# A change to a kernel

A Trainium2 kernel in Tile. Each change is traced through the code before it is run; then its result is given, and at the end why.

## The kernel

This version passes the check below.

~~~python
import itertools
from contextlib import ExitStack
import numpy as np
import concourse.bass as bass
import concourse.tile as tile
from concourse import mybir
from concourse._compat import with_exitstack
F32 = mybir.dt.float32
I32 = mybir.dt.int32
U32 = mybir.dt.uint32
AF = mybir.ActivationFunctionType
ALU = mybir.AluOpType
AX = mybir.AxisListType
PSUM = bass.MemoryType.PSUM
P = 128
D = 512
KC = D // P
DK = 128
NG = 8
NH = 4
NP = 2 * NH
SUB = 32
LEVELS = [64, 32, 16, 8, 4, 2, 1]
INNER = [16, 8, 4, 2, 1]
NF = len(LEVELS) + 1
TB = 256
CPB = TB // P
FF = 352
NFC = (FF + P - 1) // P
NE = 6
L2_EPS = 1e-6
LN_EPS = 1e-5
RMS_EPS = 1e-5
URGENT = 600
XR = 3
WE = 3
SCALE = DK ** -0.5
def _constants():
    m = np.arange(P)[:, None]
    t = np.arange(P)[None, :]
    parts = {}
    parts["ident"] = m == t
    spans = []
    for half in LEVELS:
        mid = t // (2 * half) * (2 * half) + half
        later = (m >= mid) & (m <= t)
        earlier = (m > t) & (m < mid)
        spans.append(np.where(t >= mid, later, earlier))
    spans.append(m <= t)
    parts["spans"] = np.concatenate(spans, 1)
    parts["after"] = m > t
    i = np.arange(SUB)[None, :]
    j = m % SUB
    for half in INNER:
        keep = (j // (2 * half) == i // (2 * half)) & (j // half % 2 == 0) & (i // half % 2 == 1)
        parts[f"keep{half}"] = keep[:, i[0] // half % 2 == 1]
    parts["eye"] = j == i
    for half in INNER:
        lower = (j // (2 * half) == i // (2 * half)) & (j // half % 2 == 1) & (i // half % 2 == 0)
        parts[f"lower{half}"] = lower[:, i[0] // half % 2 == 0]
    parts["down"] = np.ones((P, 1)) * (8 - np.arange(8))[None, :]
    at, n = {}, 0
    for k, v in parts.items():
        at[k] = (n, n + v.shape[1])
        n += v.shape[1]
    return np.concatenate([np.asarray(v, np.float32) for v in parts.values()], 1), at
CONSTS, AT = _constants()
@with_exitstack
def layer_kernel(
    ctx: ExitStack,
    tc: tile.TileContext,
    x: bass.AP,
    Wq: bass.AP,
    Wk: bass.AP,
    Wv: bass.AP,
    conv: bass.AP,
    Wf1: bass.AP,
    Wf2: bass.AP,
    Wb: bass.AP,
    A_log: bass.AP,
    dt_bias: bass.AP,
    Wg: bass.AP,
    bg: bass.AP,
    norm_w: bass.AP,
    Wo: bass.AP,
    gate_WT: bass.AP,
    W1: bass.AP,
    b1: bass.AP,
    W2: bass.AP,
    b2: bass.AP,
    consts: bass.AP,
    out: bass.AP,
):
    nc = tc.nc
    B, T, _ = x.shape
    H = Wq.shape[1] // DK
    NCH = T // P
    NHG = H // NH
    NBLK = T // TB
    cp = ctx.enter_context(tc.tile_pool(name="cp", bufs=1))
    wp = ctx.enter_context(tc.tile_pool(name="wp", bufs=1))
    bp = ctx.enter_context(tc.tile_pool(name="bp", bufs=1))
    kp = ctx.enter_context(tc.tile_pool(name="kp", bufs=2))
    sp = ctx.enter_context(tc.tile_pool(name="sp", bufs=2))
    dp = ctx.enter_context(tc.tile_pool(name="dp", bufs=2, space=bass.MemoryType.DRAM))
    pc = ctx.enter_context(tc.tile_pool(name="pc", bufs=3, space=PSUM))
    pf_ = ctx.enter_context(tc.tile_pool(name="pf", bufs=5, space=PSUM))
    def chain_bank(name, shape):
        return pc.tile(shape, F32, tag="chain", name=name)
    def front_bank(name, shape):
        return pf_.tile(shape, F32, tag="front", name=name)
    bank = front_bank
    def later_half(ap, half, k=1):
        return ap.rearrange("p s (n two z) -> p s n two z", two=2, z=half)[:, :, :, k, :]
    def early_half(ap, half):
        return later_half(ap, half, 0)
    cst = cp.tile([P, CONSTS.shape[1]], F32, tag="cst", name="cst")
    nc.sync.dma_start(cst, consts)
    def const(k):
        return cst[:, AT[k][0] : AT[k][1]]
    ident = const("ident")
    spans = const("spans")
    keeps = {half: const(f"keep{half}").bitcast(U32) for half in INNER}
    lowers = {half: const(f"lower{half}").bitcast(U32) for half in INNER[:-1]}
    eye = const("eye").bitcast(U32)
    eyef = const("eye")
    after = const("after")
    down = const("down")
    wb_sb = cp.tile([P, KC, H], F32, tag="wb", name="wb_sb")
    nc.sync.dma_start(wb_sb, Wb.rearrange("(kc p) n -> p kc n", p=P))
    wf1_sb = cp.tile([P, KC, DK], F32, tag="wf1", name="wf1_sb")
    nc.sync.dma_start(wf1_sb, Wf1.rearrange("(kc p) n -> p kc n", p=P))
    wf2_sb = cp.tile([P, H * NG], F32, tag="wf2", name="wf2_sb")
    nc.sync.dma_start(wf2_sb, Wf2)
    conv_sb = cp.tile([P, H, 3, 4], F32, tag="conv", name="conv_sb")
    nc.sync.dma_start(conv_sb, conv)
    dtb_sb = cp.tile([P, H * NG], F32, tag="dtb", name="dtb_sb")
    nc.sync.dma_start(dtb_sb, dt_bias.partition_broadcast(P))
    nega = cp.tile([P, H], F32, tag="nega", name="nega")
    nc.sync.dma_start(nega, A_log.partition_broadcast(P))
    nw_sb = cp.tile([P, 1], F32, tag="nw", name="nw_sb")
    nc.sync.dma_start(nw_sb, norm_w.rearrange("(p o) -> p o", o=1))
    b1_sb = cp.tile([P, NFC, NE], F32, tag="b1", name="b1_sb")
    nc.sync.dma_start(b1_sb, b1)
    gw_sb = cp.tile([P, KC, NE], F32, tag="gw", name="gw_sb")
    nc.sync.dma_start(gw_sb, gate_WT.rearrange("(kc p) n -> p kc n", p=P))
    b2_sb = cp.tile([NE, D], F32, tag="b2", name="b2_sb")
    nc.sync.dma_start(b2_sb, b2)
    nhalf = cp.tile([P, NH], F32, tag="nhalf", name="nhalf")
    nc.gpsimd.memset(nhalf, -0.5)
    phalf = cp.tile([P, NH], F32, tag="half", name="half")
    nc.gpsimd.memset(phalf, 0.5)
    zeroed = {}
    for nm, n_, shape in (
        ("aq", 3, [P, NH, P]), ("pairs", 2, [P, 2, NH, SUB]), ("XT", 1, [P, NP, P]), ("X", 1, [P, NP, P // 2]),
    ):
        zeroed[nm] = [cp.tile(shape, F32, tag=f"{nm}{i}", name=f"{nm}_{i}") for i in range(n_)]
        for t_ in zeroed[nm]:
            nc.gpsimd.memset(t_, 0.0)
    steps = {half: cp.tile([P, NP, SUB], F32, tag=f"step{half}", name=f"step{half}") for half in INNER[:-1]}
    for half in INNER[:-1]:
        nc.gpsimd.tensor_copy(steps[half], eyef[:, None, :].to_broadcast([P, NP, SUB]))
    first = cp.tile([P, NP, SUB], F32, tag="first", name="first")
    nc.gpsimd.tensor_copy(first, eyef[:, None, :].to_broadcast([P, NP, SUB]))
    nc.scalar.activation(nega, nega, AF.Exp)
    nc.vector.tensor_scalar(nega, nega, -1.0, None, ALU.mult)
    NU = NHG * NCH
    GW = H * NG
    seqs = {}
    def normed_rows(src, dst, who):
        st = sp.tile([P, 6], F32, tag="st", name=f"st_{who}")
        mv = sp.tile([P, 2], F32, tag="mv", name=f"mv_{who}")
        nc.vector.bn_stats(st, src)
        nc.vector.bn_aggr(mv, st)
        rstd = sp.tile([P, 1], F32, tag="rstd", name=f"rstd_{who}")
        nc.gpsimd.tensor_scalar(rstd, mv[:, 1:2], LN_EPS, None, ALU.add)
        nc.gpsimd.tensor_tensor(rstd, rstd, nhalf[:, :1], ALU.pow)
        nc.vector.tensor_scalar(dst, src, mv[:, 0:1], rstd[:, 0:1], ALU.subtract, ALU.mult)
    def transposed(xn, dst, who):
        pt = bank(f"pt_{who}", [P, KC, P])
        for kc in range(KC):
            nc.tensor.transpose(pt[:, kc, :], xn[:, kc * P : (kc + 1) * P], ident)
        nc.scalar.copy(dst, pt)
    def norms(b, j):
        if j == 0:
            seqs[b] = {
                "hT": {},
                "beta": bp.tile([P, NCH, H], F32, tag="beta", name=f"beta_{b}", bufs=2),
                "fg": dp.tile([NCH, NHG, NG, NH], F32, tag="fg", name=f"fg_{b}"),
                "fd": dp.tile([NCH, GW, NF * P], F32, tag="fd", name=f"fd_{b}"),
                "fe": dp.tile([NCH, P, GW], F32, tag="fe", name=f"fe_{b}"),
                "x1": dp.tile([NCH, P, D], F32, tag="x1", name=f"x1_{b}"),
                "xT": dp.tile([NCH, P, D], F32, tag="xT", name=f"xT_{b}"),
            }
        Q = seqs[b]
        xns = []
        for cc in range(CPB):
            c = j * CPB + cc
            xl = sp.tile([P, D], F32, tag="xr", name=f"xl_{b}_{c}", bufs=XR)
            nc.sync.dma_start(xl, x[b, c * P : (c + 1) * P, :])
            xn = sp.tile([P, D], F32, tag="xn", name=f"xn_{b}_{c}", bufs=3)
            normed_rows(xl, xn, f"a{b}_{c}")
            xns.append(xn)
        yield
        Q["hT"][j] = bp.tile([P, KC, TB], F32, tag="hT", name=f"hT_{b}_{j}", bufs=NBLK)
        for cc in range(CPB):
            transposed(xns[cc], Q["hT"][j][:, :, cc * P : (cc + 1) * P], f"a{b}_{j * CPB + cc}")
            yield
    def decays(b, j):
        Q = seqs[b]
        hT = Q["hT"][j]
        w_ = f"{b}_{j}"
        pf = bank(f"pf_{w_}", [P, TB])
        for kc in range(KC):
            nc.tensor.matmul(pf, wf1_sb[:, kc, :], hT[:, kc, :], start=(kc == 0), stop=(kc == KC - 1))
            if kc == 1:
                yield
        f1T = sp.tile([P, TB], F32, tag="xs", name=f"f1T_{w_}")
        nc.scalar.copy(f1T, pf)
        yield
        pbeta = bank(f"pbeta_{w_}", [P, CPB, H])
        for cc in range(CPB):
            for kc in range(KC):
                nc.tensor.matmul(
                    pbeta[:, cc, :], hT[:, kc, cc * P : (cc + 1) * P], wb_sb[:, kc, :],
                    start=(kc == 0), stop=(kc == KC - 1),
                )
            if cc + 1 < CPB:
                yield
        beta = Q["beta"][:, j * CPB : (j + 1) * CPB, :]
        nc.scalar.activation(beta, pbeta, AF.Exp, scale=-1.0)
        nc.vector.tensor_scalar(beta, beta, 1.0, None, ALU.add)
        nc.vector.reciprocal(beta, beta)
        yield
        gs = sp.tile([P, CPB, GW], F32, tag="gs", name=f"gs_{w_}", bufs=1)
        pg = bank(f"pg_{w_}", [P, CPB, GW])
        for cc in range(CPB):
            nc.tensor.matmul(
                pg[:, cc, :], f1T[:, cc * P : (cc + 1) * P], wf2_sb, start=True, stop=True,
            )
        nc.vector.tensor_add(gs, pg, dtb_sb[:, None, :].to_broadcast([P, CPB, GW]))
        u = sp.tile([P, CPB, GW], F32, tag="xs", name=f"u_{w_}")
        w = sp.tile([P, CPB, GW], F32, tag="xs", name=f"w_{w_}")
        nc.scalar.activation(u, gs, AF.Abs)
        nc.scalar.activation(u, u, AF.Exp, scale=-1.0)
        nc.vector.tensor_scalar(w, u, 1.0, None, ALU.add)
        nc.vector.scalar_tensor_tensor(u, w, -1.0, u, ALU.add, ALU.subtract)
        nc.scalar.activation(w, w, AF.Ln)
        nc.vector.tensor_sub(w, w, u)
        nc.vector.scalar_tensor_tensor(gs, gs, 0.0, w, ALU.max, ALU.add)
        gv = gs.rearrange("p c (h g) -> p (c h) g", g=NG)
        for cc in range(CPB):
            gv = gs[:, cc, :].rearrange("p (h g) -> p h g", g=NG)
            nc.gpsimd.tensor_tensor(gv, gv, nega[:, :, None].to_broadcast([P, H, NG]), ALU.mult)
        Q["gs"] = gs
        yield
    def factors_of(b, j):
        Q = seqs[b]
        gs = Q["gs"]
        for cc in range(CPB):
            c = j * CPB + cc
            for f0 in range(0, NF, 4):
                px = bank(f"px_{b}_{c}_{f0}", [P, 4, P])
                nc.tensor.matmul(
                    px[:GW].rearrange("p l t -> p (l t)"), gs[:, cc, :], spans[:, f0 * P : (f0 + 4) * P],
                    start=True, stop=True,
                )
                xs = sp.tile([P, 4, P], F32, tag="xs", name=f"xs_{b}_{c}_{f0}")
                nc.scalar.activation(xs[:GW], px[:GW], AF.Exp)
                nc.sync.dma_start(
                    Q["fd"][c][:, f0 * P : (f0 + 4) * P], xs[:GW].rearrange("p l t -> p (l t)")
                )
                if f0 + 4 >= NF:
                    fgx = sp.tile([P, 1], F32, tag="fgx", name=f"fgx_{b}_{c}", bufs=4)
                    nc.scalar.activation(fgx[:GW], px[:GW, NF - 1 - f0, P - 1 :], AF.Exp)
                    for hg in range(NHG):
                        r = slice(hg * NH * NG, (hg + 1) * NH * NG)
                        nc.sync.dma_start(Q["fg"][c, hg].rearrange("g (h o) -> h g o", o=1), fgx[r, :])
                yield
        pe = bank(f"pe_{b}_{j}", [P, CPB, GW])
        for cc in range(CPB):
            nc.tensor.matmul(pe[:, cc, :], after, gs[:, cc, :], start=True, stop=True)
        xe = sp.tile([P, CPB, GW], F32, tag="xs", name=f"xe_{b}_{j}")
        nc.scalar.activation(xe, pe, AF.Exp)
        nc.sync.dma_start(Q["fe"][j * CPB : (j + 1) * CPB].rearrange("c p n -> p c n"), xe)
        yield
    weights = {}
    carries = {}
    blocks = {}
    fronts = {}
    def load_projections(b, hg):
        cols = slice(hg * NH * DK, (hg + 1) * NH * DK)
        for nm, src in (("wq", Wq), ("wk", Wk), ("wv", Wv)):
            t_ = wp.tile([P, KC, NH * DK], F32, tag=nm, name=f"{nm}_{b}_{hg}")
            nc.sync.dma_start(t_, src.rearrange("(kc p) n -> p kc n", p=P)[:, :, cols])
            weights[nm] = t_
    def load_gates(b, hg):
        cols = slice(hg * NH * DK, (hg + 1) * NH * DK)
        weights["wg"] = wp.tile([P, KC, NH * DK], F32, tag="wg", name=f"wg_{b}_{hg}")
        nc.sync.dma_start(weights["wg"], Wg.rearrange("(kc p) n -> p kc n", p=P)[:, :, cols])
        weights["bg"] = wp.tile([P, NH * DK], F32, tag="bg", name=f"bg_{b}_{hg}")
        nc.sync.dma_start(weights["bg"], bg[cols].partition_broadcast(P))
    def load_output(b, hg):
        weights["wo"] = wp.tile([P, NH, D], F32, tag="wo", name=f"wo_{b}_{hg}")
        nc.sync.dma_start(
            weights["wo"], Wo.rearrange("(h p) n -> p h n", p=P)[:, hg * NH : (hg + 1) * NH, :]
        )
    def project(b, hg, blk, heads):
        h0 = hg * NH
        w_ = f"{b}_{hg}_{blk}"
        if heads[0] == 0:
            if blk == 0:
                load_projections(b, hg)
                carries[b, hg, 0] = bp.tile([P, NH, 3, 3], F32, tag="carry", name=f"carry_{w_}", bufs=2)
                nc.gpsimd.memset(carries[b, hg, 0], 0.0)
            if blk + 1 < NBLK:
                carries[b, hg, blk + 1] = bp.tile(
                    [P, NH, 3, 3], F32, tag="carry", name=f"carry_{w_}_n", bufs=2
                )
            blocks[b, hg, blk] = []
        pair = kp.tile([P, 2, 3, TB], F32, tag="qkv", name=f"qkv_{w_}_{heads[0]}", bufs=3)
        blocks[b, hg, blk].append(pair)
        for hh, h in enumerate(heads):
            z = kp.tile([P, 3, TB + 3], F32, tag="z", name=f"z_{w_}_{h}")
            cv = pair[:, hh]
            nc.scalar.copy(z[:, :, 0:3], carries[b, hg, blk][:, h, :, :])
            taps = conv_sb[:, h0 + h, :, :]
            for ss_ in ((0, 1), (2,)):
                pz = front_bank(f"pz_{w_}_{h}_{ss_[0]}", [P, len(ss_), TB])
                for s in ss_:
                    for kc in range(KC):
                        nc.tensor.matmul(
                            pz[:, s - ss_[0], :], weights["w" + "qkv"[s]][:, kc, h * DK : (h + 1) * DK],
                            seqs[b]["hT"][blk][:, kc, :],
                            start=(kc == 0), stop=(kc == KC - 1),
                        )
                        if kc == 1:
                            yield
                    if s == ss_[-1]:
                        nc.scalar.copy(z[:, ss_[0] : ss_[-1] + 1, 3:], pz)
                        for s_ in ss_:
                            nc.scalar.activation(cv[:, s_, :], z[:, s_, 0:TB], AF.Copy, scale=taps[:, s_, 0:1])
                    yield
            if blk + 1 < NBLK:
                nc.scalar.copy(carries[b, hg, blk + 1][:, h, :, :], z[:, :, TB:])
            for k in range(1, 4):
                for s in range(3):
                    nc.vector.scalar_tensor_tensor(
                        cv[:, s, :], z[:, s, k : k + TB], taps[:, s, k : k + 1], cv[:, s, :],
                        ALU.mult, ALU.add,
                    )
            nc.scalar.activation(cv, cv, AF.Silu)
    def front(b, hg, j):
        halves = {}, {}
        one, two = (unit(b, hg, 2 * j + i, halves[i]) for i in range(2))
        one["factors"](0)
        one["factors"](1)
        yield
        one["scaled"](0)
        yield
        two["factors"](0)
        U = {
            SUB // 2: sp.tile([P, NP, SUB], F32, tag="U16", name=f"U16_{b}_{hg}_{j}", bufs=1),
            SUB: sp.tile([P, NP, SUB], F32, tag="U32", name=f"U32_{b}_{hg}_{j}", bufs=1),
            P // 2: sp.tile([P, NP, P // 2], F32, tag="U64", name=f"U64_{b}_{hg}_{j}", bufs=1),
        }
        triangles[b, hg, j] = U
        for k, t_ in U.items():
            for i in range(2):
                halves[i][k] = t_[:, i * NH : (i + 1) * NH]
        one["products"](0)
        one["scaled"](1)
        yield
        one["norms"]()
        two["factors"](1)
        yield
        one["products"](1)
        one["placed"]()
        yield
        one["values"]()
        yield
        two["scaled"](0)
        yield
        two["norms"]()
        yield
        two["products"](0)
        two["scaled"](1)
        yield
        two["products"](1)
        two["placed"]()
        yield
        two["values"]()
        fronted.add((b, hg, j))
        yield
    triangles = {}
    fronted = set()
    def unit(b, hg, c, U):
        h0 = hg * NH
        w_ = f"{b}_{hg}_{c}"
        B_ = blocks[b, hg, c // CPB]
        cb = c % CPB
        tok = slice(cb * P, (cb + 1) * P)
        def head(h):
            return B_[h // 2][:, h % 2]
        eg = sp.tile([P, NH], F32, tag="eg", name=f"eg_{w_}", bufs=4)
        n_ = (b * NHG + hg) * NCH + c
        aq = zeroed["aq"][n_ % 3]
        pairs = zeroed["pairs"][n_ % 2]
        small = {
            nm: sp.tile([P, NH], F32, tag=nm, name=f"{nm}_{w_}", bufs=4) for nm in ("ssk", "ssq", "nk", "gam")
        }
        gam = small["gam"]
        fe = sp.tile([P, NH, NG], F32, tag="fe", name=f"fe_{w_}")
        fx, kx = {}, {}
        def factors(p):
            fx[p] = sp.tile([P, 2, NF, P], F32, tag="fx", name=f"fx_{w_}_{p}")
            for hh in range(2):
                g0 = (h0 + p * 2 + hh) * NG
                nc.sync.dma_start(
                    fx[p][:, hh].rearrange("p l t -> p (l t)"),
                    seqs[b]["fd"][c, None, g0 : g0 + NG, :].to_broadcast([DK // NG, NG, NF * P]),
                )
            if p == 1:
                nc.sync.dma_start(eg, seqs[b]["fg"][c, hg, None, :, :].to_broadcast([DK // NG, NG, NH]))
                nc.sync.dma_start(
                    fe.rearrange("p h g -> p (h g)"), seqs[b]["fe"][c, :, h0 * NG : (h0 + NH) * NG]
                )
        def scaled(p):
            if p == 0:
                made["kq2"] = sp.tile([P, NH, 2, P], F32, tag="kq2", name=f"kq2_{w_}", bufs=3)
            kq2 = made["kq2"]
            qk = B_[p][:, :, :, tok]
            q, k = qk[:, :, 0, :], qk[:, :, 1, :]
            f_ = fx[p]
            nl = len(LEVELS)
            kx[p] = []
            for l0, l1 in ((0, 3), (3, nl)):
                n = l1 - l0
                kt = sp.tile([P, n, 2, 2, P], F32, tag=f"kx{l0}", name=f"kx_{w_}_{p}_{l0}", bufs=1)
                for l in range(l0, l1):
                    kx[p].append(kt[:, l - l0])
                for l in range(l0, l1):
                    half = LEVELS[l]
                    nc.vector.tensor_mul(
                        later_half(kx[p][l][:, 0], half), later_half(q, half), later_half(f_[:, :, l, :], half)
                    )
                last = l1 == nl
                n -= last
                for hh in range(2):
                    nc.vector.tensor_mul(
                        kt[:, :n, 1, hh, :], k[:, hh, None, :].to_broadcast([P, n, P]),
                        f_[:, hh, l0 : l0 + n, :],
                    )
                if last:
                    nc.vector.tensor_mul(
                        later_half(kx[p][nl - 1][:, 1], 1), later_half(k, 1), later_half(f_[:, :, nl - 1, :], 1)
                    )
            for hh in range(2):
                nc.vector.tensor_mul(
                    kq2[:, 2 * p + hh, :, :], qk[:, hh, 0:2, :], f_[:, hh, nl, None, :].to_broadcast([P, 2, P])
                )
        pl = {}
        def products(p):
            if p == 0:
                pl["in"] = front_bank(f"pin_{w_}", [P, 4, 2, NH, SUB // 2])
                pl["mid"] = front_bank(f"pmid_{w_}", [P, 512])
                pl["out"] = front_bank(f"pout_{w_}", [P, NH, 2, P // 2])
            one = pl["mid"][:, 0 : NH * SUB].rearrange("p (s h i) -> p s h i", s=2, h=NH)
            dg = pl["mid"][:, NH * SUB : 2 * NH * SUB].rearrange("p (h i) -> p h i", h=NH)
            mid = pl["mid"][:, 2 * NH * SUB :].rearrange("p (s h i) -> p s h i", s=2, h=NH)
            pl["views"] = one, dg, mid
            work = {a: [] for a in range(0, P, SUB)}
            for hh in range(2):
                h = 2 * p + hh
                k = [t_[:, :, hh, :] for t_ in kx[p]]
                for a in work:
                    r = slice(a, a + SUB)
                    t_ = slice(cb * P + a, cb * P + a + SUB)
                    if a < P // 2:
                        work[a].append((pl["out"][r, h, :, :], k[0][:, 1, r], k[0][:, :, P // 2 :]))
                    if a % (2 * SUB) == 0:
                        work[a].append((mid[r, :, h, :], k[1][:, 1, r], k[1][:, :, a + SUB : a + 2 * SUB]))
                    for l in range(2, len(LEVELS)):
                        half = LEVELS[l]
                        out = pl["in"][r, l - 2, :, h, :] if half > 1 else one[r, :, h, :]
                        work[a].append((
                            out.rearrange("p s (n z) -> p s n z", z=half),
                            k[l][:, 1, r] if half > 1 else head(h)[:, 1, t_],
                            later_half(k[l][:, :, r], half),
                        ))
                    work[a].append((dg[r, h, :], head(h)[:, 1, t_], head(h)[:, 0, t_]))
            spent = {a: 0 for a in work}
            while any(work.values()):
                a = min((a for a in work if work[a]), key=lambda a: spent[a])
                o, l_, r_ = work[a].pop(0)
                spent[a] += int(np.prod(o.shape[1:]))
                nc.tensor.matmul(o, l_, r_, start=True, stop=True, tile_position=(0, a))
        def placed():
            one, dg, mid = pl["views"]
            flat = pairs.rearrange("p s h i -> p (s h) i")
            nc.vector.copy_predicated(
                flat[:, :NH, :], eye[:, None, :].to_broadcast([P, NH, SUB]), dg
            )
            for l, half in enumerate(INNER):
                src = pl["in"][:, l] if half > 1 else one
                nc.vector.copy_predicated(
                    later_half(flat, half),
                    keeps[half][:, None, :].to_broadcast([P, 2 * NH, SUB // 2]).rearrange(
                        "p s (n z) -> p s n z", z=half
                    ),
                    src.rearrange("p s h (n z) -> p (s h) n z", z=half),
                )
            h64 = P // 2
            nc.scalar.copy(aq[:h64, :, h64:], pl["out"][:h64, :, 0, :])
            nc.vector.scalar_tensor_tensor(
                U[SUB // 2], pairs[:, 1, :, :], -1.0, gam[:, :, None].to_broadcast([P, NH, SUB]),
                ALU.mult, ALU.mult,
            )
            nc.vector.scalar_tensor_tensor(
                U[h64][:h64], pl["out"][:h64, :, 1, :], -1.0, gam[:h64, :, None].to_broadcast([h64, NH, h64]),
                ALU.mult, ALU.mult,
            )
            for a in range(0, P, SUB):
                r = slice(a, a + SUB)
                g = gam[r, :, None].to_broadcast([SUB, NH, SUB])
                nc.scalar.copy(aq[r, :, r], pairs[r, 0, :, :])
                if a % (2 * SUB) == 0:
                    nx = slice(a + SUB, a + 2 * SUB)
                    nc.scalar.copy(aq[r, :, nx], mid[r, 0, :, :])
                    nc.vector.scalar_tensor_tensor(U[SUB][r], mid[r, 1, :, :], -1.0, g, ALU.mult, ALU.mult)
        def turned(s):
            pt = chain_bank(f"pt{s}_{w_}", [P, NH, DK])
            for h in range(NH):
                nc.tensor.transpose(pt[:, h, :], head(h)[:, s, tok], ident)
            return pt
        def squares(pt, ss):
            junk = sp.tile([P, DK], F32, tag="y2", name=f"{ss}2_{w_}", bufs=1)
            for h in range(NH):
                nc.scalar.activation(junk, pt[:, h, :], AF.Square, accum_out=small[ss][:, h : h + 1])
        def norms():
            kht = made["kht"] = sp.tile([P, NH, DK], F32, tag="kht", name=f"kht_{w_}", bufs=3)
            pk = turned(1)
            squares(pk, "ssk")
            nc.vector.tensor_mul(
                kht.rearrange("p h (d g) -> p h d g", g=NG), pk.rearrange("p h (d g) -> p h d g", g=NG),
                fe[:, :, None, :].to_broadcast([P, NH, DK // NG, NG]),
            )
            nc.vector.tensor_scalar(small["ssk"], small["ssk"], L2_EPS, None, ALU.add)
            nc.gpsimd.tensor_tensor(small["nk"], small["ssk"], phalf, ALU.pow)
            nc.vector.reciprocal(small["gam"], small["ssk"])
            nc.vector.tensor_mul(small["gam"], small["gam"], seqs[b]["beta"][:, c, h0 : h0 + NH])
            pq = turned(0)
            squares(pq, "ssq")
            nc.vector.tensor_scalar(
                small["ssq"], small["ssq"], L2_EPS, RMS_EPS / SCALE ** 2, ALU.add, ALU.mult
            )
        def values():
            pv = turned(2)
            vt = made["vt"] = sp.tile([P, NH, DK], F32, tag="vt", name=f"vt_{w_}")
            nc.vector.tensor_mul(vt, pv, small["nk"][:, :, None].to_broadcast([P, NH, DK]))
        made = fronts[b, hg, c] = {"eg": eg, "aq": aq, "gam": small["gam"], "eq": small["ssq"]}
        return {
            "factors": factors, "scaled": scaled, "products": products, "norms": norms,
            "values": values, "placed": placed,
        }
    def gate(b, hg, c):
        w_ = f"{b}_{hg}_{c}"
        if c == 0:
            load_gates(b, hg)
        hT = seqs[b]["hT"][c // CPB]
        pgt = front_bank(f"pgt_{w_}", [P, NH * DK])
        for kc in range(KC):
            nc.tensor.matmul(
                pgt, hT[:, kc, c % CPB * P : (c % CPB + 1) * P], weights["wg"][:, kc, :],
                start=(kc == 0), stop=(kc == KC - 1),
            )
            if kc + 1 < KC:
                yield
        gt = sp.tile([P, NH, DK], F32, tag="gt", name=f"gt_{w_}")
        gtf = gt.rearrange("p h v -> p (h v)")
        nc.vector.tensor_add(gtf, pgt, weights["bg"])
        nc.scalar.activation(gtf, gtf, AF.Silu)
        opened[b, hg, c] = gt
        yield
    state = {}
    opened = {}
    inverses = {}
    outputs = {}
    def inverse(b, hg, j):
        w_ = f"{b}_{hg}_{j}"
        U = triangles.pop((b, hg, j))
        quads = range(0, P, SUB)
        xt = sp.tile([P, NP, SUB], F32, tag="xt32", name=f"xt32_{w_}", bufs=1)
        xn = sp.tile([P, NP, SUB], F32, tag="xn32", name=f"xn32_{w_}", bufs=1)
        nc.vector.copy_predicated(
            later_half(first, 1),
            keeps[1][:, None, :].to_broadcast([P, NP, SUB // 2]).rearrange("p s (n z) -> p s n z", z=1),
            later_half(U[SUB // 2], 1),
        )
        nc.vector.transpose(xn, first)
        for half in reversed(INNER[:-1]):
            pn = chain_bank(f"pn_{w_}_{half}", [P, NP, SUB // 2])
            for h in range(NP):
                for a in quads:
                    r = slice(a, a + SUB)
                    nc.tensor.matmul(
                        pn[r, h : h + 1, :].rearrange("p s (n z) -> p s n z", z=half), U[SUB // 2][r, h, :],
                        early_half(xn[r, h : h + 1, :], half), start=True, stop=True, tile_position=(a, a),
                    )
            Q = steps[half]
            nc.vector.copy_predicated(
                early_half(Q, half),
                lowers[half][:, None, :].to_broadcast([P, NP, SUB // 2]).rearrange(
                    "p s (n z) -> p s n z", z=half
                ),
                pn.rearrange("p s (n z) -> p s n z", z=half),
            )
            yield
            xt_ = first if half == 2 else xt
            px = chain_bank(f"pxx_{w_}_{half}", [P, NP, SUB // 2])
            for h in range(NP):
                for a in quads:
                    r = slice(a, a + SUB)
                    nc.tensor.matmul(
                        px[r, h : h + 1, :].rearrange("p s (n z) -> p s n z", z=half), xt_[r, h, :],
                        early_half(Q[r, h : h + 1, :], half), start=True, stop=True, tile_position=(a, a),
                    )
            nc.scalar.copy(early_half(xn, half), px.rearrange("p s (n z) -> p s n z", z=half))
            nc.vector.transpose(xt, xn)
            yield
        xx = xt, xn
        XT = zeroed["XT"][0]
        X = zeroed["X"][0]
        h64 = P // 2
        for a in quads:
            r = slice(a, a + SUB)
            nc.gpsimd.tensor_copy(XT[r, :, r], xx[0][r])
            if a < h64:
                nc.gpsimd.tensor_copy(X[r, :, r], xx[1][r])
        pn = chain_bank(f"pn_{w_}_{SUB}", [P, NP, SUB])
        n32 = sp.tile([P, NP, SUB], F32, tag="n32", name=f"n32_{w_}", bufs=1)
        pairs_ = [(slice(a, a + SUB), slice(a + SUB, a + 2 * SUB), a) for a in (0, h64)]
        for h in range(NP):
            for r, nx, a in pairs_:
                nc.tensor.matmul(
                    pn[nx, h, :], U[SUB][r, h, :], xx[1][r, h, :], start=True, stop=True,
                    tile_position=(a, a + SUB),
                )
        for r, nx, a in pairs_:
            nc.scalar.copy(n32[nx], pn[nx])
        yield
        po = chain_bank(f"po32_{w_}", [P, NP, SUB])
        px = chain_bank(f"px32_{w_}", [P, NP, SUB])
        for h in range(NP):
            for r, nx, a in pairs_:
                nc.tensor.matmul(
                    po[r, h, :], n32[nx, h, :], xx[0][nx, h, :], start=True, stop=True,
                    tile_position=(a + SUB, a),
                )
            r, nx, a = pairs_[0]
            nc.tensor.matmul(
                px[nx, h, :], xx[0][nx, h, :], n32[nx, h, :], start=True, stop=True,
                tile_position=(SUB, SUB),
            )
        r, nx, a = pairs_[0]
        nc.scalar.copy(X[nx, :, r], px[nx])
        for r, nx, a in pairs_:
            nc.scalar.copy(XT[r, :, nx], po[r])
        yield
        pn = chain_bank(f"pn_{w_}_{h64}", [P, NP, h64])
        n64 = sp.tile([P, NP, h64], F32, tag="n64", name=f"n64_{w_}", bufs=1)
        for h in range(NP):
            nc.tensor.matmul(
                pn[h64:, h, :], U[h64][:h64, h, :], X[:h64, h, :], start=True, stop=True,
                tile_position=(0, h64),
            )
        nc.scalar.copy(n64[h64:], pn[h64:])
        yield
        po = chain_bank(f"po64_{w_}", [P, NP, h64])
        for h in range(NP):
            nc.tensor.matmul(
                po[:h64, h, :], n64[h64:, h, :], XT[h64:, h, h64:], start=True, stop=True,
                tile_position=(h64, 0),
            )
        nc.scalar.copy(XT[:h64, :, h64:], po[:h64])
        inverses[b, hg, j] = XT
        yield
    def chain(b, hg, c):
        w_ = f"{b}_{hg}_{c}"
        made = fronts.pop((b, hg, c))
        kq2, kht, eg, aq, vt, gam, eq = (made[k] for k in ("kq2", "kht", "eg", "aq", "vt", "gam", "eq"))
        XT = inverses[b, hg, c // 2][:, c % 2 * NH : (c % 2 + 1) * NH]
        gt = opened.pop((b, hg, c))
        S = state.pop((b, hg), None)
        if S is not None:
            pk = chain_bank(f"pk_{w_}", [P, NH, DK])
            for h in range(NH):
                nc.tensor.matmul(pk[:, h, :], kq2[:, h, 1, :], S[:, h, :], start=True, stop=True)
            nc.vector.tensor_sub(vt, vt, pk)
        yield
        pdl = chain_bank(f"pdl_{w_}", [P, NH, DK])
        for h in range(NH):
            nc.tensor.matmul(pdl[:, h, :], XT[:, h, :], vt[:, h, :], start=True, stop=True)
        dl = sp.tile([P, NH, DK], F32, tag="dl", name=f"dl_{w_}", bufs=1)
        nc.vector.tensor_mul(dl, pdl, gam[:, :, None].to_broadcast([P, NH, DK]))
        yield
        po = chain_bank(f"po_{w_}", [P, NH, DK])
        for h in range(NH):
            if S is not None:
                nc.tensor.matmul(po[:, h, :], kq2[:, h, 0, :], S[:, h, :], start=True, stop=False)
            nc.tensor.matmul(po[:, h, :], aq[:, h, :], dl[:, h, :], start=(S is None), stop=True)
        y = gt
        nc.vector.tensor_mul(y, po, gt)
        yield
        if c + 1 < NCH:
            psu = chain_bank(f"psu_{w_}", [P, NH, DK])
            for h in range(NH):
                nc.tensor.matmul(psu[:, h, :], kht[:, h, :], dl[:, h, :], start=True, stop=True)
            Sn = S
            if S is None:
                Sn = sp.tile([P, NH, DK], F32, tag="S", name=f"S_{w_}", bufs=1)
                nc.vector.tensor_copy(Sn, psu)
            else:
                for h in range(NH):
                    nc.vector.scalar_tensor_tensor(
                        Sn[:, h, :], S[:, h, :], eg[:, h : h + 1], psu[:, h, :], ALU.mult, ALU.add
                    )
            state[b, hg] = Sn
        ssy = sp.tile([P, NH], F32, tag="ssy", name=f"ssy_{w_}")
        y2 = sp.tile([P, DK], F32, tag="y2", name=f"y2_{w_}", bufs=1)
        for h in range(NH):
            nc.scalar.activation(y2, y[:, h, :], AF.Square, accum_out=ssy[:, h : h + 1])
        nc.vector.scalar_tensor_tensor(ssy, ssy, 1.0 / DK, eq, ALU.mult, ALU.add)
        nc.gpsimd.tensor_tensor(ssy, ssy, nhalf[:, :NH], ALU.pow)
        for h in range(NH):
            nc.scalar.activation(y[:, h, :], y[:, h, :], AF.Copy, scale=ssy[:, h : h + 1])
        yield
        pyt = chain_bank(f"pyt_{w_}", [P, NH, P])
        for h in range(NH):
            nc.tensor.transpose(pyt[:, h, :], y[:, h, :], ident)
        yT = sp.tile([P, NH, P], F32, tag="yT", name=f"yT_{w_}", bufs=1)
        nc.scalar.activation(yT, pyt, AF.Copy, scale=nw_sb[:, 0:1])
        outputs[b, hg, c] = yT
        yield
    def output(b, hg, c):
        w_ = f"{b}_{hg}_{c}"
        Q = seqs[b]
        yT = outputs.pop((b, hg, c))
        if c == 0:
            load_output(b, hg)
        xr = sp.tile([P, D], F32, tag="xr", name=f"xr_{w_}", bufs=XR)
        nc.sync.dma_start(xr, Q["x1"][c] if hg else x[b, c * P : (c + 1) * P, :])
        pw = front_bank(f"pw_{w_}", [P, D])
        for h in range(NH):
            nc.tensor.matmul(pw, yT[:, h, :], weights["wo"][:, h, :], start=(h == 0), stop=(h == NH - 1))
            if h + 1 < NH:
                yield
        nc.vector.tensor_add(xr, xr, pw)
        nc.sync.dma_start(Q["x1"][c], xr)
        if hg == NHG - 1:
            xn = sp.tile([P, D], F32, tag="xn", name=f"xn_f{b}_{c}", bufs=3)
            normed_rows(xr, xn, f"f{b}_{c}")
            rested[b, c] = xn
        yield
    rested = {}
    def tokens(b, c):
        Q = seqs[b]
        if c % 2 == 0:
            while (b, c) not in rested:
                yield
            for _ in range(8 if c == 0 or b == B - 1 else 0):
                yield
        xt = sp.tile([P, KC, P], F32, tag="xt", name=f"xt_{b}_{c}")
        transposed(rested.pop((b, c)), xt, f"f{b}_{c}")
        nc.sync.dma_start(Q["xT"][c], xt.rearrange("p k t -> p (k t)"))
        if c == 0:
            Q["sums"] = sp.tile([P, NCH, KC], F32, tag="sums", name=f"sums_{b}", bufs=1)
        nc.vector.tensor_reduce(Q["sums"][:, c, :], xt, AX.X, ALU.add)
        yield
    def choose(b):
        Q = seqs[b]
        mean = sp.tile([P, KC], F32, tag="mean", name=f"mean_{b}", bufs=1)
        nc.vector.tensor_reduce(mean, Q["sums"].rearrange("p c k -> p k c"), AX.X, ALU.add)
        nc.vector.tensor_scalar(mean, mean, 1.0 / T, None, ALU.mult)
        meanx = sp.tile([P, KC, P], F32, tag="xn", name=f"meanx_{b}", bufs=3)
        nc.gpsimd.tensor_copy(meanx, mean[:, :, None].to_broadcast([P, KC, P]))
        yield
        for _ in range(3):
            yield
        plg = bank(f"plg_{b}", [P, NE])
        for kc in range(KC):
            nc.tensor.matmul(plg, meanx[:, kc, :], gw_sb[:, kc, :], start=(kc == 0), stop=(kc == KC - 1))
        def small(nm, n, dt=F32):
            return sp.tile([P, n], dt, tag=nm, name=f"{nm}_{b}", bufs=1)
        pr = small("pr", 8)
        nc.vector.memset(pr, -1.0)
        mx = small("mx", 1)
        nc.vector.tensor_reduce(mx, plg, AX.X, ALU.max, negate=True)
        nc.scalar.activation(pr[:, :NE], plg, AF.Exp, bias=mx[:, 0:1])
        yield
        tot = small("tot", 1)
        nc.vector.tensor_reduce(tot, pr[:, :NE], AX.X, ALU.add)
        nc.vector.reciprocal(tot, tot)
        nc.vector.tensor_scalar(pr[:, :NE], pr[:, :NE], tot[:, 0:1], None, ALU.mult)
        top = small("top", 2)
        at = small("at", 2)
        key = small("key", 8)
        hot = small("hot", 16)
        for k in range(2):
            nc.vector.tensor_reduce(top[:, k : k + 1], pr, AX.X, ALU.max)
            nc.vector.scalar_tensor_tensor(key, pr, top[:, k : k + 1], down, ALU.is_ge, ALU.mult)
            nc.vector.tensor_reduce(at[:, k : k + 1], key, AX.X, ALU.max)
            one = hot[:, k * 8 : (k + 1) * 8]
            nc.vector.tensor_scalar(one, down, at[:, k : k + 1], None, ALU.is_equal)
            if k == 0:
                nc.vector.scalar_tensor_tensor(pr, one, -4.0, pr, ALU.mult, ALU.add)
            yield
        nc.vector.tensor_add(tot, top[:, 0:1], top[:, 1:2])
        nc.vector.reciprocal(tot, tot)
        nc.vector.tensor_scalar(top, top, tot[:, 0:1], None, ALU.mult)
        gates = small("gates", 8)
        nc.vector.tensor_scalar(gates, hot[:, 0:8], top[:, 0:1], None, ALU.mult)
        nc.vector.scalar_tensor_tensor(gates, hot[:, 8:16], top[:, 1:2], gates, ALU.mult, ALU.add)
        for _ in range(4):
            yield
        pgT = bank(f"pgT_{b}", [8, P])
        nc.tensor.transpose(pgT, gates, ident)
        gT = sp.tile([8, P], F32, tag="gT", name=f"gT_{b}", bufs=1)
        nc.scalar.copy(gT, pgT)
        ati = small("ati", 2, I32)
        nc.vector.tensor_scalar(at, at, -1.0, 8.0, ALU.mult, ALU.add)
        nc.vector.tensor_copy(ati, at)
        Q["gT"] = gT
        Q["top"] = top
        Q["b1"] = []
        for k in range(2):
            b1e = small(f"b1e{k}", NFC * NE).rearrange("p (f e) -> p f e", e=NE)
            b1c = small(f"b1c{k}", NFC)
            nc.vector.tensor_mul(b1e, b1_sb, hot[:, None, k * 8 : k * 8 + NE].to_broadcast([P, NFC, NE]))
            nc.vector.tensor_reduce(b1c, b1e, AX.X, ALU.add)
            Q["b1"].append(b1c)
        for _ in range(4):
            yield
        Q["e"] = [nc.sync.value_load(ati[0:1, k : k + 1], min_val=0, max_val=NE - 1) for k in range(2)]
        yield
        if b == B - 1:
            Q["w"] = []
            for k in range(2):
                w1 = wp.tile([P, KC, FF], F32, tag=("wq", "wk")[k], name=f"w1_{b}_{k}")
                w2 = wp.tile([P, NFC, D], F32, tag=("wv", "wg")[k], name=f"w2_{b}_{k}")
                nc.sync.dma_start(w1, first_weights(b, k))
                for fc in range(NFC):
                    n = min(P, FF - fc * P)
                    nc.sync.dma_start(w2[:n, fc, :], second_weights(b, k, fc))
                Q["w"].append((w1, w2))
    def first_weights(b, k):
        e = seqs[b]["e"][k]
        return W1[bass.ds(e, 1)].rearrange("o (k p) f -> p (o k) f", p=P)
    def second_weights(b, k, fc):
        e = seqs[b]["e"][k]
        return W2[bass.ds(e, 1), fc * P : min((fc + 1) * P, FF), :].rearrange("o p d -> p (o d)")
    def experts(b):
        Q = seqs[b]
        work = [
            (c, kind, k, fc) for c in range(NCH) for kind in range(2) for k in range(2) for fc in range(NFC)
        ]
        per = len(work) // NCH
        got = {}
        def load(i):
            if i >= len(work):
                return
            c, kind, k, fc = work[i]
            n = min(P, FF - fc * P)
            if i % per == 0:
                got["xt", c] = xt = sp.tile([P, KC, P], F32, tag="xt", name=f"xte_{b}_{c}")
                nc.sync.dma_start(xt.rearrange("p k t -> p (k t)"), Q["xT"][c])
            if "w" in Q:
                w1, w2 = Q["w"][k]
                got[i] = w2[:n, fc, :] if kind else w1[:, :, fc * P : fc * P + n]
                return
            t_ = sp.tile([P, D], F32, tag="we", name=f"we_{b}_{i}", bufs=WE)
            if kind:
                got[i] = t_[:n]
                nc.sync.dma_start(got[i], second_weights(b, k, fc))
            else:
                got[i] = t_.rearrange("p (k f) -> p k f", k=KC)[:, :, :n]
                nc.sync.dma_start(got[i], first_weights(b, k)[:, :, fc * P : fc * P + n])
        for i in range(WE):
            load(i)
        yield
        for i, (c, kind, k, fc) in enumerate(work):
            n = min(P, FF - fc * P)
            if i % per == 0:
                xt = got.pop(("xt", c))
                hs = sp.tile([P, 2, NFC, P], F32, tag="hs", name=f"hs_{b}_{c}", bufs=1)
                pf = None
            w = got.pop(i)
            if kind == 0:
                ph = bank(f"ph_{b}_{i}", [P, P])
                for kc in range(KC):
                    nc.tensor.matmul(ph[:n], w[:, kc, :], xt[:, kc, :], start=(kc == 0), stop=(kc == KC - 1))
                nc.scalar.activation(hs[:n, k, fc, :], ph[:n], AF.Gelu, bias=Q["b1"][k][:n, fc : fc + 1])
                nc.vector.tensor_scalar(hs[:n, k, fc, :], hs[:n, k, fc, :], Q["top"][:n, k : k + 1], None, ALU.mult)
            else:
                if pf is None:
                    xr = sp.tile([P, D], F32, tag="xr", name=f"xre_{b}_{c}", bufs=XR)
                    nc.sync.dma_start(xr, Q["x1"][c])
                    pf = bank(f"pfo_{b}_{c}", [P, D])
                    nc.tensor.matmul(pf, Q["gT"][:NE, :], b2_sb, start=True, stop=False)
                    yield
                last = i % per == per - 1
                nc.tensor.matmul(pf, hs[:n, k, fc, :], w, start=False, stop=last)
                if last:
                    nc.vector.tensor_add(xr, xr, pf)
                    nc.sync.dma_start(out[b, c * P : (c + 1) * P, :], xr)
            load(i + WE)
            yield
    prs = [(b, hg, j) for b in range(B) for hg in range(NHG) for j in range(NBLK)]
    parts = [list(range(i * NH // CPB, (i + 1) * NH // CPB)) for i in range(CPB)]
    NS = NHG * NBLK
    begun = {}
    first_slot = -4
    sparse = set()
    beside = {}
    def also(n, order, g):
        beside.setdefault(max(n, first_slot), []).append((order, g))
    def some(g, k):
        for _ in range(k):
            if next(g, g) is g:
                return
            yield
    def idle(k):
        for _ in range(k):
            yield
    for b in range(B):
        for j in range(NBLK):
            n = NS * b + j
            g = norms(b, j)
            also(n - 3, 1, some(g, 1))
            also(n - 3, 4, idle(2))
            also(n - 3, 5, g)
            also(n - 3, 6, idle(3))
            also(n - 3, 7, decays(b, j))
            also(n - 3, 8, idle(2))
            also(n - 3, 9, factors_of(b, j))
        for c in range(NCH):
            also(NS * (b + 1) - NBLK + (c + 1) // 2, 0 if c % 2 else 3, tokens(b, c))
        n = NS * (b + 1) + 1
        also(n, 5, choose(b))
        g = experts(b)
        also(n, 8, some(g, 1))
        for c in range(NCH):
            also(n + 1 + c, 6, some(g, 4 * NFC + 1))
            sparse.add(n + 1 + c)
    def at(n):
        return prs[n] if 0 <= n < len(prs) else None
    def of(make, n, *k):
        if not at(n):
            return iter(())
        b, hg, j = at(n)
        return make(b, hg, 2 * j + k[0]) if k else make(b, hg, j)
    def part(n, i):
        return project(*at(n), parts[i]) if at(n) else iter(())
    def dense(n):
        yield from of(output, n - 1, 1)
        yield from of(gate, n, 1)
        p = part(n + 2, 0)
        yield from some(p, 4)
        while at(n) and (*at(n)[:2], 2 * at(n)[2]) not in outputs:
            yield
        yield from of(output, n, 0)
        yield from of(gate, n + 1, 0)
        yield from p
        while at(n + 1) and at(n + 1) not in fronted:
            yield
        yield from part(n + 2, 1)
    def slot(n):
        d = dense(n)
        c_ = itertools.chain(of(chain, n, 0), of(chain, n, 1))
        f_ = begun.pop(n + 1, iter(()))
        e_ = itertools.chain(*(g for _, g in sorted(beside.pop(n, []), key=lambda x: x[0])))
        def step(g):
            next(g, None)
        def urgent(g):
            with tc.high_priority(URGENT):
                next(g, None)
        def fill(k):
            for _ in range(k):
                next(d, None)
        step(f_)
        urgent(c_)
        fill(2)
        urgent(f_)
        fill(2)
        urgent(c_)
        fill(1)
        urgent(f_)
        fill(1)
        urgent(f_)
        urgent(c_)
        fill(1)
        step(f_)
        urgent(c_)
        urgent(f_)
        fill(4)
        urgent(c_)
        step(f_)
        fill(4)
        urgent(f_)
        fill(6)
        i_ = of(inverse, n + 1)
        for k in range(12):
            urgent(i_)
            fill(1 if k % 5 in (2, 4) else 2)
            for _ in range(1 if n in sparse else 2):
                step(e_)
            if k in (0, 1, 3, 4, 9):
                urgent(c_)
            if k == 2:
                urgent(f_)
            if k == 5 and at(n + 2):
                begun[n + 2] = of(front, n + 2)
            if k in (5, 8) and at(n + 2):
                step(begun[n + 2])
        for g in (c_, f_, i_, d, e_):
            for _ in g:
                pass
    with tc.manual_schedule(engines={mybir.EngineType.PE}):
        for n in range(first_slot, max(max(beside), len(prs)) + 1):
            slot(n)
_ORDER = [
    "x", "Wq", "Wk", "Wv", "conv", "Wf1", "Wf2", "Wb", "A_log", "dt_bias", "Wg", "bg", "norm_w", "Wo",
    "gate_WT", "W1", "b1", "W2", "b2", "consts",
]
def laid_out(i):
    def turned(w):
        w = np.asarray(w)
        return w.reshape(-1, NG, DK // NG, w.shape[1]).transpose(0, 2, 1, 3).reshape(w.shape)
    def taps(w):
        return np.asarray(w).reshape(-1, P, 4).transpose(1, 0, 2)
    a = {n: i["L0_attn_" + n] for n in ("Wq", "Wk", "Wv", "Wf1", "Wf2", "Wb", "A_log", "dt_bias", "Wg", "bg", "norm_w", "Wo")}
    a["x"] = i["L0_attn_hidden_states"]
    for n in ("Wq", "Wk"):
        a[n] = turned(np.asarray(a[n]).T).T
    conv = {s: np.asarray(i["L0_attn_conv_" + s]) for s in "qkv"}
    a["conv"] = np.stack([taps(conv["v"] if s == "v" else turned(conv[s])) for s in "qkv"], axis=2)
    a["gate_WT"] = np.asarray(i["L0_ffn_gate_W"]).T
    for n in ("W1", "b1", "W2", "b2"):
        a[n] = i["L0_ffn_" + n]
    a["b1"] = np.pad(a["b1"], ((0, 0), (0, NFC * P - FF))).reshape(NE, NFC, P).transpose(2, 1, 0)
    a["consts"] = CONSTS
    return {n: np.ascontiguousarray(a[n]) for n in _ORDER}
def kernel(**inputs):
    import concourse.bacc as bacc
    from concourse.bass_utils import run_bass_kernel_spmd
    nc = bacc.Bacc("TRN2", target_bir_lowering=False, num_devices=1, dynamic_dma_scratch_size=4096)
    arrays, args = {}, []
    for name, a in laid_out(inputs).items():
        arrays[f"in_{name}_dram"] = a
        args.append(nc.dram_tensor(f"in_{name}_dram", a.shape, mybir.dt.from_np(a.dtype), kind="ExternalInput").ap())
    shape = arrays["in_x_dram"].shape
    args.append(nc.dram_tensor("out_0_dram", shape, F32, kind="ExternalOutput").ap())
    with tile.TileContext(nc) as tc:
        layer_kernel(tc, *args)
    r = run_bass_kernel_spmd(nc, [arrays], core_ids=[0])
    return r.results[0]["out_0_dram"]
~~~

## The check

Each version is built for the chip and then run in the instruction-level simulator with its race detector on. The run must end, and the outputs must be finite and agree with the reference within bounds. A version can fail by a data race, a semaphore race, a deadlock, NaN or inf, wrong values, a read of memory that it has not written, or a refusal by the build. The simulator fills memory that was never written with NaN and refuses most reads of bytes that still belong to an earlier tile. Tile gives a tile its slot at its first write; tiles of one tag take their slots in the order in which the code first writes them, while other ready work may be reordered; a deadlock over slots is found when the kernel is built.

## Change 1, to the kernel above

~~~diff
--- before.py
+++ after.py
@@ -919,7 +919,7 @@
     parts = [list(range(i * NH // CPB, (i + 1) * NH // CPB)) for i in range(CPB)]
     NS = NHG * NBLK
     begun = {}
-    first_slot = -4
+    first_slot = -1
     sparse = set()
     beside = {}
     def also(n, order, g):
@@ -934,6 +934,8 @@
             yield
     for b in range(B):
         for j in range(NBLK):
+            if b == 0 and j < 2:
+                continue
             n = NS * b + j
             g = norms(b, j)
             also(n - 3, 1, some(g, 1))
@@ -974,6 +976,24 @@
         while at(n + 1) and at(n + 1) not in fronted:
             yield
         yield from part(n + 2, 1)
+    def opening():
+        d = itertools.chain(part(0, 0), part(0, 1))
+        def with_dense(g, k=1):
+            for _ in g:
+                for _ in range(k):
+                    next(d, None)
+        with_dense(norms(0, 0), 0)
+        one = norms(0, 1)
+        next(one)
+        with_dense(decays(0, 0))
+        with_dense(one)
+        with_dense(range(3))
+        with_dense(factors_of(0, 0))
+        begun[0] = of(front, 0)
+        next(begun[0])
+        with_dense(decays(0, 1))
+        with_dense(d)
+        next(begun[0])
     def slot(n):
         d = dense(n)
         c_ = itertools.chain(of(chain, n, 0), of(chain, n, 1))
@@ -987,6 +1007,8 @@
         def fill(k):
             for _ in range(k):
                 next(d, None)
+                if n < 0:
+                    step(e_)
         step(f_)
         urgent(c_)
         fill(2)
@@ -1026,7 +1048,9 @@
             for _ in g:
                 pass
     with tc.manual_schedule(engines={mybir.EngineType.PE}):
-        for n in range(first_slot, max(max(beside), len(prs)) + 1):
+        opening()
+        also(-1, 0, factors_of(0, 1))
+        for n in range(-1, max(max(beside), len(prs)) + 1):
             slot(n)
 _ORDER = [
     "x", "Wq", "Wk", "Wv", "conv", "Wf1", "Wf2", "Wb", "A_log", "dt_bias", "Wg", "bg", "norm_w", "Wo",
~~~

### Trace

**Step 1. The hunks in order.**
- `first_slot = -1`: clamp used by `also`; indices of `beside`.
- `if b == 0 and j < 2: continue`: removes norms, decays and factors of blocks 0 and 1 of sequence 0 from `beside`.
- `opening()`: issues `norms`, `decays`, `factors_of`, `project` and two steps of `front(0)`. Among the tags it touches are `xr`, `xn`, `hT`, `xs`, `gs`, `qkv`, `z`, `carry`, `fx`, `kx*`, `kq2`, PSUM tag `front` (5 banks), and DRAM `fd`, `fg`, `fe`.
- `fill` gains `if n < 0: step(e_)`: order of PE work in slot -1 only.
- The main loop calls `opening()`, queues `factors_of(0, 1)` in slot -1, and starts at -1.

**Step 2. Names and Python flow.** `begun`, `also`, `of`, `part` and `seqs` exist before `opening` runs. `also(-1, ...)` runs before `slot(-1)` pops `beside`, and `max(-1, first_slot)` is -1. In `slot`, `e_` and `step` are bound before `fill` is called. `with_dense(d)` iterates `d` and also calls `next(d, None)` inside. The outer loop simply meets StopIteration once the inner call has exhausted it, so every step of `d` executes.

**Step 3. Is each thing made before use in `opening`?** `with_dense(norms(0, 0), 0)` runs all three yields without touching `d`; it creates `seqs[0]` and `hT[0]`. `next(one)` loads and normalises block 1. `decays(0, 0)` has yields at kc 1, after `f1T`, after pbeta cc 0, after beta, and at the end: 5 steps. The first `next(d)` enters `project(0,0,0,[0,1])`, which loads wq, wk, wv, sets both carries and `blocks[0,0,0] = []`, then reads `hT[0]`. Present. The rest of `one` gives 2 steps and makes `hT[1]`; then 3 idle steps; `factors_of(0, 0)` gives 2 chunks × 2 groups + 1 = 5. That makes 15 dense steps. `decays(0, 1)` brings 20 of 24 (each part: 2 heads × 6), and `with_dense(d)` completes the rest, the last `Silu` included.

**Step 4. Does `front(0)` start too early?** Its first `next` builds both units. `B_ = blocks[b, hg, c // CPB]` is the list object for block 0, which exists and may be appended to later. That step only issues `factors(0)` and `factors(1)`, reading `fd[0]`, `fg[0]`, `fe[0]`, all stored by the finished `factors_of(0, 0)`. The second `next`, after `with_dense(d)`, runs `scaled(0)` with `B_[0]` complete. Tile tracks the DRAM tiles' RAW dependencies, and the Trainium skill's DMA page says that only a completion semaphore orders a dependent DMA; Tile emits those. Closed.

**Step 5. `gs` with one buffer.** Block 0's `gs` is written in `decays(0, 0)`, and its last readers are the `pe` matmuls at the end of `factors_of(0, 0)`. Only then does `decays(0, 1)` write a new `gs` and set `Q["gs"]`. `factors_of(0, 1)` first evaluates `gs = Q["gs"]` at its first step in slot -1, when it is block 1's. If there is a block 2, its `norms` entry has order 1 and its `decays` order 7, both behind order 0. No mix-up of blocks.

**Step 6. Does `front(1)` read `fd[2]`, `fd[3]` before they are stored?** This is the sharpest question, since `factors_of(0, 1)` moved into slot -1, the same slot that begins `front(1)`. A load issued before its store would see unwritten DRAM. `begun[n + 2]` is first stepped at k = 5. Before the k loop, `fill` totals 2+2+1+1+1+4+4+6 = 21, each with one `step(e_)`. `factors_of(0, 1)` has 5 steps and sits first in `e_`. It finishes within the fifth fill, far ahead of k = 5. The `fe` store, its last step, is included.

**Step 7. Does `front(0)` get to its end in slot -1?** It has 11 yields and 2 are taken. The slot makes eight calls before the k loop and one at k = 2: 2 + 9 = 11, and `fronted.add` sits before yield 11. `inverse(0)` is called from k = 0, after call 10 has done `two["placed"]()`, so `triangles` is complete. The entry state equals what the two calls at k = 5 and 8 gave in the previous scheme.

**Step 8. PSUM slots, five `front` banks under a fixed PE order.** Could the new interleaving hold six? Between `products(0)` and `placed`, three banks (`pin`, `pmid`, `pout`) wait for a later PE step. `dense(-1)` keeps at most one open: `pz` is paused between kc halves, and `some(p, 4)` ends just after the s = 0,1 bank is evacuated, before `pgt` opens. `e_` is one sequence. Its `px` and `pe` are filled in a single step and drained by ScalarE without a further matmul. Sum 3 + 1 + 1 = 5. If block 2 exists, `pf` or `pbeta` can be open across a yield, again one at a time: still 5. `turned` and `inverse` use the `chain` tag. In `opening` the most is `pz` plus one.

**Step 9. Does draining those banks depend on later PE work?** `px` needs an `xs` slot of 2, freed by a DMA store. In `decays`, `f1T` occupies one `xs` slot until the `pg` matmuls, `u` takes the other, and `w` waits for `f1T`, whose readers are earlier on PE. `project` does not use `xs`. The `pz` copy needs a `z` slot of 2, released by vector taps writing into `pair`. `qkv` has 3: block 0 holds 2, `part(1, 0)` takes the third, and `part(1, 1)` comes only after `at(n + 1) not in fronted` clears, so the products that read block 0 already stand before it. No cycle.

**Step 10. Remaining rotating tiles.** `xn` (3): the two of block 0 are transposed before block 1's two are written. `xr` (3) is freed by the normalisation. `fx` (2): `two["factors"](0)` follows `one["scaled"](0)`, so slot 0 is releasable. `carry` (2): indices 0 and 1 first, index 2 only in `part(2)`. `hT` has NBLK buffers. No tile grows, so SBUF use is unchanged. For `hT[1]`, `part(1, 0)` in slot -1 reads what `opening` wrote.

**Step 11. Operand rules and shapes.** No new instruction form appears, only reordered calls of existing generators. PE groups interleaved in `opening` (`pz` with `pf`, `pbeta`, `pt`) are in different banks. The PSUM page's warning that one group's first matmul clears another's bits covers a shared bank only, which two live tiles never have. T and B are not printed. `norms(0, 1)` needs NBLK ≥ 2, which the printed call in `opening` presumes; later entries of `beside` with n-3 ≥ -1 keep their slots.

**Step 12. Weighing.** No fault was found. The riskiest new access is the load of `fd[2]` by `front(1)` in slot -1 against the store from the delayed `factors_of(0, 1)`; it is closed by `if n < 0: step(e_)` with 21 fills before k = 5. Second is bank pressure reaching exactly five. The arithmetic per element is unchanged, so values should match. The forecast is a pass, with a slot deadlock as the residual risk.

Verdict before the run: it passes the check (chance of passing: 90 in 100).

### Result

The version passed the check. It also gave the right result on a Trainium2 chip.

## Why change 1 passed

A near version read memory that it had not written, or went out of bounds:

~~~text
RuntimeError: Attempt to read data for sbuf tensor U16_0_0_0_520 (id: 104) accessed memory that's partially uninitialized
~~~

From that version to this one:

~~~diff
--- before.py
+++ after.py
@@ -994,4 +994,5 @@
         with_dense(decays(0, 1))
         with_dense(d)
+        next(begun[0])
     def slot(n):
         d = dense(n)
~~~

The place that could most easily break is the count of `front(0)` steps before `inverse(0)`. `front` has 11 steps, and step 10 runs `two["placed"]()`, which fills the second half of `U16`, `U32` and `U64`. In slot -1, `f_` is called eight times before the `k` loop, and `urgent(i_)` starts `inverse` at `k = 0`. Two calls in `opening` plus eight make ten, so `inverse` meets complete triangles. The line that keeps this right is the last `next(begun[0])` in `opening`.

The near version lacks only that line. There 1 + 8 = 9 steps had run, and the ninth ends at `two["products"](0)` and `two["scaled"](1)`. `U16` then held only what `one["placed"]()` wrote to its first `NH` planes. The first vector operation of `inverse` reads `later_half(U[SUB // 2], 1)` across all `NP` planes. The message names `U16_0_0_0` as "partially uninitialized", which fits; it does not print the reading instruction, so that one is likely. In other slots the calls at `k in (5, 8)` supply the same two steps.

The rule comes from the code and the message: a read placed before its write in the code has no earlier write to depend on.

The trace in hindsight. Step 7 decided it: 2 + 8 = 10 steps before `inverse(0)`, and the near run confirms the need for the tenth. Step 10 is false in "index 2 only in part(2)": `project` of block 1, reached by `part(1, 0)` in slot -1, makes `carries[b, hg, blk + 1]`, index 2, when NBLK exceeds 2. It is safe, since block 0 was projected in `opening`. Step 12 is false in "closed by `if n < 0: step(e_)`": without that line the loop still takes 2 × 6 = 12 steps of `e_` before `begun[1]` is stepped at `k = 5`, and `factors_of(0, 1)` needs five. Step 12 also ranked `fd[2]` above the `U16` count. The pass settles the doubt about a deadlock at five `front` banks for this build.

To carry over. When a hand-written prologue replaces warm-up slots of interleaved generators, count the steps each generator has taken when its consumer first runs, and match them to the step that writes the last part of the shared tile.
